# A change to a kernel

A Trainium2 kernel in raw Bass. Each change is traced through the code before it is run; then its result is given, and at the end why.

## The kernel

This version passes the check below. Parts that the changes do not touch are left out, as marked.

~~~python
import concourse.bass as bass
from concourse import mybir
from contextlib import ExitStack
INPUTS = ['x', 'src', 'dst', 'edge_attr_3', 'L0_gnn_W1', 'L0_gnn_b1', 'L0_gnn_W2',
          'L0_mix_Wq', 'L0_mix_Wk', 'L0_mix_Wv', 'L0_mix_Wo', 'L0_mix_bo', 'L0_mix_ln1_g', 'L0_mix_ln1_b',
          'L0_mix_W1', 'L0_mix_b1', 'L0_mix_W2', 'L0_mix_b2', 'L0_mix_ln2_g', 'L0_mix_ln2_b',
          'L0_ffn_gate_w', 'L0_ffn_gate_b', 'L0_ffn_w1', 'L0_ffn_b1', 'L0_ffn_w2', 'L0_ffn_b2',
          'L0_ffn_gamma', 'L0_ffn_beta']
def build(nc, x, src, dst, edge_attr, gnn_W1, gnn_b1, gnn_W2,
          Wq, Wk, Wv, Wo, bo, ln1_g, ln1_b, W1, b1, W2, b2, ln2_g, ln2_b,
          gate_w, gate_b, ew1, eb1, ew2, eb2, gamma, beta, out):
    f32, f32r, bf16, i32 = mybir.dt.float32, mybir.dt.float32r, mybir.dt.bfloat16, mybir.dt.int32
    ALU, ACT, AX = mybir.AluOpType, mybir.ActivationFunctionType, mybir.AxisListType
    ds = bass.ds
    N, D = x.shape
    T = 125
    NT = N // T
    GT = 5
    NG = NT // GT
# ... lines 20 to 29 left out
    ET = 125
# ... lines 31 to 41 left out
    EA = 3
    NE, F = ew1.shape[0], ew1.shape[2]
    NFE = F // 128
    SL = 128
    MT = (2 * N + NE * (SL - 1)) // SL
# ... lines 47 to 53 left out
    slot_in = dram("slot_in", (MT * SL, D), f32)
    slot_out = dram("slot_out", (MT * SL, D), f32)
    with ExitStack() as ctx:
        def sb(name, shape, dt=f32):
            return ctx.enter_context(nc.sbuf_tensor(name, shape, dt))
        def pb(name, shape, dt=f32):
            return ctx.enter_context(nc.psum_tensor(name, shape, dt))
        def sem(name):
            return ctx.enter_context(nc.semaphore(name))
        X = sb("X", [T, NT * D])
        agg = sb("agg", [T, NT * D])
# ... lines 65 to 83 left out
        hn = sb("hn", [T, GT, D])
        es = sb("es", [T, GT, D])
        qe = sb("qe", [T, GT, D])
        TT = sb("TT", [128, KD, GT * T])
        QT = sb("QT", [128, KD, GT * T])
        V5 = sb("V5", [T, GT, KD, 129])
# ... lines 90 to 93 left out
        mv5 = sb("mv5", [T, GT, 2])
        std5 = sb("std5", [T, GT])
        mvA = sb("mvA", [T, NT, 2])
        stdA = sb("stdA", [T, NT])
        rstd_t = sb("rstd_t", [T, NT])
        st5b = sb("st5b", [T, GT, 6])
        mv5b = sb("mv5b", [T, GT, 2])
        std5b = sb("std5b", [T, GT])
        rs5b = sb("rs5b", [T, GT])
# ... lines 103 to 176 left out
        gam_s = sb("gam_s", [T, D])
        bet_s = sb("bet_s", [T, D])
# ... lines 179 to 196 left out
        ejf = sb("ejf", [1, MT])
        ej_row = sb("ej_row", [1, MT], i32)
        pos1f = sb("pos1f", [T, NT])
# ... lines 200 to 207 stand in the diff
        W2e = [W2_s[:, NFE * i:NFE * i + NFE, :] for i in range(2)] + [
            SC[:, 2 * KD * F + NFE * D * i:2 * KD * F + NFE * D * (i + 1)].rearrange("p (c d) -> p c d", d=D) for i in range(2)]
        b1e = [sb(f"b1e{i}", [128, NFE]) for i in range(XB)]
        b2e = [sb(f"b2e{i}", [128, D])[:, :] for i in range(2)] + [eT[:, i, 0:D] for i in range(2)]
        xs = [sb(f"xs{i}", [128, D])[:, :] for i in range(2)] + [TT[:, i, 0:D] for i in range(2)]
# ... lines 213 to 218 stand in the diff
        x_in = [sem(f"x_in{i}") for i in range(NG)]
        gw_in, par_in, dst_in, br_in, late_in = sem("gw_in"), sem("par_in"), sem("dst_in"), sem("br_in"), sem("late_in")
# ... lines 221 to 227 stand in the diff
        base_step, bc_ready, bc_cp = sem("base_step"), sem("bc_ready"), sem("bc_cp")
        t_step, t_idx, rows_in, t_cast, t_T, t_cp, a_split, rounds_done = (sem(n) for n in (
            "t_step", "t_idx", "rows_in", "t_cast", "t_T", "t_cp", "a_split", "rounds_done"))
        a_out = [sem(f"a_out{i}") for i in range(2)]
        st_ready, e_done, z_done, r_done, lo_done, oh_done, s_done, acc_done = (sem(n) for n in (
            "st_ready", "e_done", "z_done", "r_done", "lo_done", "oh_done", "s_done", "acc_done"))
        g_in = [sem(f"g_in{i}") for i in range(PG * ST)]
        at_in = [sem(f"at_in{i}") for i in range(PG)]
        settle_pool, settle_dve, settle_act, settle_pe = (sem(f"settle_{n}") for n in ("pool", "dve", "act", "pe"))
        lnc_done = sem("lnc_done")
        ring_full, ring_act, row_full, row_dve = (sem(n) for n in ("ring_full", "ring_act", "row_full", "row_dve"))
        hn_done = sem("hn_done")
        wA_in, wQ_in, wF_in = sem("wA_in"), sem("wQ_in"), sem("wF_in")
        a_stat, a_aggr, a_mv, a_std, a_rstd = (sem(n) for n in ("a_stat", "a_aggr", "a_mv", "a_std", "a_rstd"))
        b_stat, b_aggr, b_std, b_rstd = (sem(n) for n in ("b_stat", "b_aggr", "b_std", "b_rstd"))
        l_init, k_max, m_new, nb_done, cd_done, m_cp, corr_done = (sem(n) for n in (
            "l_init", "k_max", "m_new", "nb_done", "cd_done", "m_cp", "corr_done"))
        cn_done, rk_done = sem("cn_done"), sem("rk_done")
        q_max, q_exp, q_sum, q_rec, q_norm = (sem(n) for n in ("q_max", "q_exp", "q_sum", "q_rec", "q_norm"))
# ... lines 247 to 253 stand in the diff
            "fi_in", "f_u", "f_stat", "f_aggr", "f_std", "f_rstd", "f_n", "out_done", "fp_cp"))
        def tile(buf, t, n=1):
            return buf[:, ds(t * D, n * D)]
        RING_GA, RING_GB = 2 * GT + 4, 3 * GT + 2 * NF
        ROW_GA, ROW_GB = GT + 2, 3 * GT
        RING_A, RING_L = NT, NG * RING_GA + 1 + NG * RING_GB
# ... lines 260 to 262 left out
        HN_L = 3 * NT
# ... lines 264 to 268 left out
        RING_B, ROW_B = RING_M + 1, ROW_M + GT + KD
# ... lines 270 to 281 left out
        def pe_edges(ge, group, s, first=False):
# ... lines 283 to 293 left out
        def dve_low(ge, s):
            for k in range(2):
                nc.vector.wait_ge(r_done, ge * 2 + (k + 1))
                nc.vector.scalar_tensor_tensor(zl[:, k, :], z[:, k, :], 0.0, zr[:, s, k, :].bitcast(f32), ALU.max, ALU.subtract).then_inc(lo_done, 1)
        def dve_acc(ge, reg):
# ... lines 299 to 301 left out
            nc.vector.tensor_tensor(part, sum_bank[0:T, 0:D], part, ALU.add).then_inc(acc_done, 1)
# ... lines 303 to 309 left out
        def dve_edges(e, ge, group, s, first=False, last=False):
# ... lines 311 to 314 left out
            for k in range(2):
# ... lines 316 to 318 left out
                nc.vector.tensor_tensor(z[:, k, :], edge_bank[k][0:ET, :],
                                        G[:, ST * s + 2 * k:ST * s + 2 * k + 2, :].rearrange("p j d -> p (j d)"),
                                        ALU.add).then_inc(z_done, 1)
# ... lines 322 to 342 left out
        def sp_attr(ge, e, s, first=False):
# ... lines 344 to 366 left out
        def dve_tables_b(r):
# ... lines 368 to 372 left out
            rows = attr_rows.rearrange("p (c e a) -> p c a e", e=ET, a=EA)
# ... lines 374 to 434 left out
        def _(sp):
# ... lines 436 to 459 left out
            sp.dma_start(gw_s[:, :, :], gate_w.rearrange("(k p) e -> p k e", p=128)).then_inc(late_in, 16)
            sp.dma_start(gb_s[:, :], gate_b.unsqueeze(0).to_broadcast([T, NE])).then_inc(late_in, 16)
            sp.dma_start(gam_s[:, :], gamma.unsqueeze(0).to_broadcast([T, D])).then_inc(late_in, 16)
            sp.dma_start(bet_s[:, :], beta.unsqueeze(0).to_broadcast([T, D])).then_inc(late_in, 16)
# ... lines 464 to 468 left out
            for i in range(8):
                sp.dma_start(slot_in.rearrange("(a i p) d -> i p a d", i=8, p=128)[i],
                             zerob[:, :].unsqueeze(1).to_broadcast([128, MT // 8, D])).then_inc(slots_zero, 16)
# ... lines 472 to 488 left out
            with sp.Fori(0, NG) as g:
                for j in range(GT):
                    sp.wait_ge(row_dve, g * GT + j + 2)
                    sp.dma_start(P_d[ds((g * GT + j) * T, T), :], es[:, j, :]).then_inc(p_out[j], 16)
            sp.wait_ge(xcopied, NT + GT)
            sp.dma_start(xn_d.rearrange("(t p) d -> p t d", p=T), X[:, :].rearrange("p (t d) -> p t d", d=D)).then_inc(xn_out, 16)
# ... lines 495 to 516 left out
            with sp.Fori(EG_LAST + 1, NEG) as g:
# ... lines 518 to 520 left out
            with sp.Fori(0, NG) as g:
                sp.wait_ge(row_dve, g * (2 * GT) + ROW_C + 1)
                sp.dma_start(es[:, :, :], xn_d[ds(g * GT * T, GT * T), :].rearrange("(t p) d -> p t d", p=T)).then_inc(c_in, 16)
                sp.dma_start(qe[:, :, :], x[ds(g * GT * T, GT * T), :].rearrange("(t p) d -> p t d", p=T)).then_inc(c_in, 16)
            def store_tile(m, s):
                sp.dma_start(slot_out[ds(m * SL, SL), :], yo[s][:, :]).then_inc(yo_out[s], 16)
            def expert_tile(m, s, first=False):
                ex = sp.value_load(ej_row[0:1, ds(m, 1)], min_val=0, max_val=NE - 1)
                if not first:
                    sp.wait_ge(row_dve, m + (ROW_E + 2 - XB))
                    store_tile(m - XB, s % 2)
                load(xs[s], slot_in[ds(m * SL, SL), :], xs_in[s])
                load(W1e[s], ew1[ds(ex, 1)].rearrange("o (k p) f -> p (o k) f", p=128), w1_in[s])
                load(b1e[s][:, :], eb1[ds(ex, 1), :].rearrange("o (p c) -> p (o c)", c=NFE), w1_in[s])
# ... lines 535 to 541 stand in the diff
                for s in range(XB):
                    expert_tile(i * XB + s, s)
            for s in range(XB):
                sp.wait_ge(row_dve, MT + (ROW_E + 2 - XB + s))
# ... lines 546 to 553 stand in the diff
            for t, v in ((ident, 0.0), (identb, 0.0), (headmask, 1.0), (tri, 1.0)):
                pool.memset(t[:, :], v).then_inc(cdep, 1)
            pool.memset(ones[:, :], 1.0).then_inc(consts, 1)
            pool.memset(onesb[:, :], 1.0).then_inc(consts, 1)
            pool.memset(epsc[:, :], EPS).then_inc(consts, 1)
            pool.memset(V5[:, :, :, 128:129], 1.0).then_inc(consts, 1)
# ... lines 560 to 583 left out
            pool.memset(agg[:, :], 0.0).then_inc(consts, 1)
# ... lines 585 to 588 left out
            for q in range(4):
                for j in range(3):
                    for h in range(KD):
                        o = 32 * q + 9 * j
                        pool.tensor_copy(WS[:, h, q, o:o + 9].rearrange("p (i c) -> p i c", c=EA),
                                         wparts[:, j, h, 0:EA].unsqueeze(1).to_broadcast([128, 3, EA])).then_inc(ws_done, 1)
                        pool.tensor_copy(WS[:, h, q, 32 * q + 27 + j:32 * q + 28 + j], wparts[:, j, h, EA:EA + 1]).then_inc(ws_done, 1)
            for j in range(GT):
                pool.wait_ge(p_out[j], 16 * NG + 16)
            pool.wait_ge(t_cp, 5)
            pool_edges(0)
# ... lines 600 to 637 stand in the diff
            act.sem_inc(xcopied, GT)
            act.wait_ge(wT_T, 1)
            act.activation(W1T[:, :, :].rearrange("p k d -> p (k d)"), bank[6][:, :], ACT.Copy).then_inc(wT_cp, 1)
            for i in range(2):
                act.wait_ge(wT_T, 2 + i)
                act.activation(W2T[:, 2 * i:2 * i + 2, :].rearrange("p k d -> p (k d)"), bank[7 if i == 0 else 5][:, :], ACT.Copy).then_inc(wT_cp, 1)
            def std(to, var, s):
                act.activation(to, var, ACT.Sqrt, bias=epsc[0:T, :]).then_inc(s, 1)
# ... lines 646 to 649 left out
                                         bias=shift(k), scale=gain(k))
                ins.then_inc(ring_act, 1)
            def copy_tile(u, loc, to, w, parts=128):
# ... lines 653 to 661 stand in the diff
                    act.activation(tile(X, g * GT + j), hn[:, j, :], ACT.Copy).then_inc(xcopied, 1)
                    copy_tile(g * GT + j, j, TT[:, :, j * T:(j + 1) * T], T)
            act.wait_ge(ws_done, 49)
            act.activation(Wst[:, :], bank[5][:, :].bitcast(bf16), ACT.Copy).then_inc(wT_cp, 1)
# ... lines 666 to 674 left out
            with act.Fori(0, L) as l:
                act.wait_ge(ring_act, l * RING_L + (RING_A + 1))
                act.sem_inc(settle_act, 1)
                act.activation(lnc[:, :], lnp[:, ds(l * 8, 8)], ACT.Copy).then_inc(lnc_done, 1)
                act.activation(b1c[:, :], b1_s[:, ds(l * NF, NF)], ACT.Copy).then_inc(lnc_done, 1)
                act.wait_ge(lnc_done, l * 2 + 2)
                act.sem_inc(settle_act, 1)
                def ln_col(w, k):
                    return lnc[:, 2 * w + k:2 * w + k + 1]
                act.wait_ge(a_mv, l * NG + NG)
                std(stdA[:, :], mvA[:, :, 1], a_std)
                both(l * EG_L + EG_FIRST)
                def normalised(u, loc):
                    for j in range(GT):
                        features(u + j, loc + j, j, lambda k: ln_col(0, k), lambda k: ln_col(1, k))
# ... lines 690 to 704 left out
                def q_softmax(r, n):
                    act.wait_ge(row_dve, r + GT + 1)
                    act.sem_inc(settle_act, 1)
                    act.activation(qe[:, :, :], qe[:, :, :], ACT.Exp, scale=SCALE).then_inc(q_exp, 1)
# ... lines 709 to 713 left out
                def second(g, last=False):
                    n0, u0 = l * NT + g * GT, l * RING_L + g * RING_GB + (RING_A + RING_B)
# ... lines 716 to 719 left out
                    act.wait_ge(b_aggr, n0 + GT)
# ... lines 721 to 742 left out
            with act.Fori(EG_LAST, NEG) as e:
                both(e)
            more_rounds(act, act_tables, lambda r: both(r * NEG), lambda e, ge: both(ge), lambda r: both(r * NEG + (NEG - 1)))
            with act.Fori(0, NG) as g:
# ... lines 747 to 756 left out
                std(std5[:, :], mv5[:, :, 1], c_std)
                for j in range(GT):
                    act.wait_ge(hn_done, g * GT + (HN_C + j + 1))
                    copy_tile(pt0 + 2 * GT + j, 2 * GT + j, TT[:, :, j * T:(j + 1) * T], T)
                act.activation(tile(agg, g * GT, GT), hn[:, :, :].rearrange("p j d -> p (j d)"), ACT.Copy).then_inc(c_zcp, 1)
# ... lines 762 to 771 stand in the diff
            def hidden(u, s):
                act.wait_ge(ring_full, u + 1)
# ... lines 774 to 783 left out
            with act.Fori(0, MT // XB - 1) as i:
# ... lines 785 to 788 left out
            with act.Fori(0, NG) as g:
                act.wait_ge(f_aggr, g * GT + GT)
                std(std5b[:, :], mv5b[:, :, 1], f_std)
        @block.tensor
        def _(pe):
            pe.sem_inc(s_done, 2)
            pe.sem_inc(cn_done, 1)
# ... lines 796 to 819 left out
            def tile_T(u, loc, rows, parts=T):
                to = slot(u, loc)
# ... lines 822 to 824 left out
            def row(u, loc, products, cols=D, parts=T):
                to = row_slot(u, loc)
# ... lines 827 to 830 left out
            with pe.Fori(0, NG) as g:
                for j in range(GT):
                    pe.wait_ge(hn_done, g * GT + j + 1)
# ... lines 834 to 854 left out
            with pe.Fori(0, L) as l:
# ... lines 856 to 858 left out
                def normalised(h, u, loc):
                    for j in range(GT):
                        pe.wait_ge(hn_done, h + j + 1)
                        tile_T(u + j, loc + j, hn[:, j, :])
                normalised(l * HN_L + NT, l * RING_L + RING_A, 0)
                with pe.Fori(0, NG) as g:
# ... lines 865 to 867 left out
                    for pc, (a, b) in enumerate(PC):
                        for h in range(KD):
                            loc = 2 * pc + h
                            pe.wait_ge(ring_act, u0 + 1)
                            to = slot(u0 + loc, loc)
# ... lines 873 to 879 left out
                    for pc, (a, b) in enumerate(PC):
                        for j in range(a, b):
                            loc = 4 + j
                            pe.wait_ge(ring_act, u0 + (2 * pc + 3))
                            to = slot(u0 + loc, loc)
# ... lines 885 to 888 left out
                    for pc, (a, b) in enumerate(PC):
                        to = row_slot(r0 + GT + pc, GT + pc)
# ... lines 891 to 906 left out
                to = slot(uM, 0)
# ... lines 908 to 918 left out
                def second(g, last=False):
                    n0, h0 = l * NG + g, l * HN_L + g * (2 * GT) + (2 * NT + GT)
# ... lines 921 to 935 left out
                    for f in range(NF):
                        for pc, (a, b) in enumerate(PC):
                            loc = 2 * GT + 2 * f + pc
                            pe.wait_ge(ring_act, u0 + GT + b + 1)
                            to = slot(u0 + loc, loc)
# ... lines 941 to 961 left out
            def pe_first(r):
                pe.wait_ge(t_cp, r * 5 + 5)
                pe.sem_inc(settle_pe, 1)
# ... lines 965 to 969 left out
            pe.wait_ge(late_in, 64)
            with pe.Fori(0, NG) as g:
# ... lines 972 to 981 left out
                for j in range(GT):
                    pe.wait_ge(hn_done, g * GT + (HN_C + j + 1))
# ... lines 984 to 1009 left out
            def expert_tile(m, mi, s, first=False, last=False):
                u = m * 2 + (RING_E + 1)
                pe.wait_ge(ring_act, u + 1 if first else u)
# ... lines 1013 to 1015 left out
                if not first:
# ... lines 1017 to 1021 left out
            expert_tile(0, 0, 0, first=True)
            with pe.Fori(0, MT // XB - 1) as i:
# ... lines 1024 to 1030 left out
        @block.vector
        def _(dve):
            dve.sem_inc(z_done, 4)
# ... lines 1034 to 1040 stand in the diff
            for j in range(GT):
                dve.sem_inc(p_out[j], 16)
            chain = [0]
# ... lines 1044 to 1050 left out
            dve.tensor_reduce(hl[:, 0:EC], dt, AX.X, ALU.max)
            link(dve.tensor_reduce(hl[:, EC:2 * EC], dt, AX.X, ALU.min))
            link(dve.tensor_tensor(above, hl[:, :].unsqueeze(2).to_broadcast([EP, 2 * EC, NT - 1]),
                                   thr[:, :].unsqueeze(1).to_broadcast([EP, 2 * EC, NT - 1]), ALU.is_ge))
            link(dve.tensor_reduce(hlb[:, :], above, AX.X, ALU.add))
            link(dve.scalar_tensor_tensor(hlb[:, 0:EC], hlb[:, 0:EC], 1.0, hlb[:, EC:2 * EC], ALU.add, ALU.subtract))
            dve.tensor_tensor(spread, ident[0:EP, 0:EP].unsqueeze(1).to_broadcast([EP, 2 * EC, EP]),
                              hlb[:, :].unsqueeze(2).to_broadcast([EP, 2 * EC, EP]), ALU.mult).then_inc(bc_ready, 1)
# ... lines 1059 to 1063 left out
            dve.tensor_tensor(w4r[:, :, :], w4[:, :, :], wparts[:, 0, :, :], ALU.subtract).then_inc(wparts_done, 1)
# ... lines 1065 to 1067 left out
            dve.tensor_tensor(wparts[:, 2, :, :], w4r[:, :, :], wparts[:, 1, :, :], ALU.subtract).then_inc(wparts_done, 1)
# ... lines 1069 to 1071 left out
            dve.tensor_tensor(browr[:, :], browf[:, :], bparts[:, 0, :], ALU.subtract).then_inc(brp_done, 1)
# ... lines 1073 to 1075 left out
            dve.tensor_tensor(bparts[:, 2, :], browr[:, :], bparts[:, 1, :], ALU.subtract).then_inc(brp_done, 1)
# ... lines 1077 to 1081 left out
            link(dve.tensor_tensor_scan(cum[:, :], n_bc, n_bc, 0.0, ALU.add, ALU.max))
            dve.tensor_scalar(rjunk[:, :], thr2[:, :], cum[0:1, NS - 1:NS], None, ALU.is_lt, ALU.add, accum_out=rcnt[:, :])
            link(dve.tensor_tensor(junk, n_bc, cum[:, :], ALU.subtract))
            dve.tensor_copy(rounds_i[:, :], rcnt[:, :]).then_inc(rounds_done, 1)
            link(dve.tensor_tensor(junk, junk, lo_bc, ALU.add))
            dve.memset(dg[:, NS - 1:NS], 0.0)
            link(dve.tensor_tensor(dg[:, 0:NS - 1], junk[:, 1:NS], junk[:, 0:NS - 1], ALU.subtract))
            dve_tables_a(0)
            def aggregate(s_stat, s_aggr, n, st, mv):
                for j in range(GT):
                    dve.wait_ge(s_stat, n + j + 1)
                    dve.sem_inc(settle_dve, 1)
                    dve.bn_aggr(mv[:, j, :], st[:, j, :]).then_inc(s_aggr, 1)
            def stats(rows, s_stat, s_aggr, n, st, mv):
                dve.sem_inc(settle_dve, 1)
# ... lines 1097 to 1121 stand in the diff
                dve_edges(e * PG + s, group * PG + s, group, s, first=first, last=last)
            def both(e, group, first=False, last=False):
                for s in range(PG):
                    edges(e, group, s, first=first and s == 0, last=last and s == PG - 1)
            for e in range(EG_FIRST):
                both(e, e, first=e == 0)
            dve.wait_ge(xcopied, NT + GT)
            for i in range(2):
                dve.wait_ge(a_out[i], AC // 2 * 48)
# ... lines 1131 to 1137 stand in the diff
                both(l * EG_L + EG_FIRST, l * EG_L + EG_FIRST)
                dve.memset(ctxS[:, :, :], 0.0).then_inc(l_init, 1)
# ... lines 1140 to 1149 stand in the diff
                def first(g, after):
                    eg = l * EG_L + g + (EG_FIRST + EG_A)
                    u0, r0, q0 = l * RING_L + g * RING_GA + (RING_A + GT), l * ROW_L + g * ROW_GA + ROW_A, l * (2 * NG) + g * 2
                    for pc, (a, b) in enumerate(PC):
                        for h in range(KD):
                            loc = 2 * pc + h
                            dve.wait_ge(ring_full, u0 + loc + 1)
                            dve.reduce_max(pm[:, h:h + 1], RING[loc % 3][:, 0:(b - a) * T], axis=AX.X).then_inc(k_max, 1)
# ... lines 1158 to 1162 left out
                        dve.tensor_scalar(nb[:, pc, :], mN[:, :], -SCALE, None, ALU.mult).then_inc(nb_done, 1)
                        dve.wait_ge(nb_done, q0 + pc + 1)
                        dve.scalar_tensor_tensor(cdiff[:, pc, :], mO[:, :], SCALE, nb[:, pc, :], ALU.mult, ALU.add).then_inc(cd_done, 1)
                        dve.wait_ge(cd_done, q0 + pc + 1)
                        dve.tensor_copy(mO[:, :], mN[:, :]).then_inc(m_cp, 1)
                        for j in range(a, b):
                            dve.wait_ge(row_full, r0 + j + 1)
                            dve.tensor_copy(V5[:, j, :, 0:128], ROW[j % 2][0:T, 0:D].rearrange("p (k n) -> p k n", k=KD)).then_inc(row_dve, 1)
                    edges(eg, eg, 0)
                    dve.wait_ge(row_full, r0 + GT)
                    dve.sem_inc(settle_dve, 1)
# ... lines 1174 to 1189 left out
                def queries(r, rloc, n):
                    for j in range(GT):
                        q_ps = heads(ROW[(rloc + j) % 2][0:T, 0:D])
                        dve.wait_ge(row_full, r + j + 1)
                        dve.reduce_max(qm[:, j, :], q_ps, axis=AX.X).then_inc(q_max, 1)
                        dve.wait_ge(q_max, n * GT + j + 1)
                        dve.tensor_tensor(heads(qe[:, j, :]), q_ps, per_head(qm[:, j, :]), ALU.subtract).then_inc(row_dve, 1)
                def q_softmax(n):
                    dve.wait_ge(q_exp, n + 1)
                    dve.reduce_sum(qs[:, :, :].rearrange("p j h -> p (j h)"), all_heads, axis=AX.X).then_inc(q_sum, 1)
                    dve.wait_ge(q_sum, n + 1)
                    dve.reciprocal(qr[:, :, :], qs[:, :, :]).then_inc(q_rec, 1)
                    dve.wait_ge(q_rec, n + 1)
                    dve.tensor_tensor(all_heads, all_heads, qr[:, :, :].rearrange("p j h -> p (j h)").unsqueeze(2).to_broadcast([T, GT * H, DH]),
                                      ALU.mult).then_inc(q_norm, 1)
                rM, eM = l * ROW_L + (ROW_A + ROW_M), l * EG_L + (EG_FIRST + EG_M)
                dve.wait_ge(row_dve, rM + 1)
                dve.reciprocal(rk[:, :], ctxS[:, :, 128]).then_inc(rk_done, 1)
                dve.tensor_tensor(ctxN[:, :, :], ctxS[:, :, 0:128], headmask[:, :].unsqueeze(1).to_broadcast([128, KD, 128]),
                                  ALU.mult).then_inc(cn_done, 1)
# ... lines 1210 to 1214 left out
                for h in range(KD):
                    dve.wait_ge(row_full, rM + (GT + h + 1))
                    dve.tensor_scalar(M_s[:, h, :], ROW[(GT + h) % 2][:, 0:D], rk[:, h:h + 1], None, ALU.mult).then_inc(row_dve, 1)
                def second(g, last=False):
                    n0, lg = l * NT + g * GT, l * NG + g
# ... lines 1220 to 1224 left out
                    def with_stats(write, written, s_stat, s_aggr, n, st, mv):
                        def stat(j):
                            dve.wait_ge(row_dve, written(j))
                            dve.sem_inc(settle_dve, 1)
                            dve.bn_stats(st[:, j, :], tile(X, g * GT + j)).then_inc(s_stat, 1)
# ... lines 1230 to 1235 left out
                    def residual(j, loc):
                        dve.wait_ge(row_full, r0 + loc + 1)
                        dve.tensor_tensor(tile(X, g * GT + j), ROW[loc % 2][0:T, 0:D], tile(X, g * GT + j), ALU.add).then_inc(row_dve, 1)
                    with_stats(lambda j: residual(j, j), lambda j: r0 + j + 2, b_stat, b_aggr, n0, st5b, mv5b)
                    dve.wait_ge(b_std, lg + 1)
                    dve.reciprocal(rs5b[:, :], std5b[:, :]).then_inc(b_rstd, 1)
                    dve.wait_ge(b_rstd, lg + 1)
                    dve.wait_ge(b_aggr, n0 + GT)
                    for j in range(GT):
                        dve.tensor_scalar(hn[:, j, :], tile(X, g * GT + j), mv5b[:, j, 0:1], rs5b[:, j:j + 1],
                                          ALU.subtract, ALU.mult).then_inc(hn_done, 1)
                    step(0)
                    step(1)
                    if not last:
                        dve.wait_ge(ring_full, u0 + 2 * GT)
                        dve.sem_inc(settle_dve, 1)
                        normalised(g + 1)
# ... lines 1253 to 1258 left out
                    def output(j):
                        if j % 2:
                            step(6 + j // 2)
                        if j == 1 and not last:
# ... lines 1263 to 1269 stand in the diff
            for e in range(EG_LAST, NEG):
                both(e, e, last=e == NEG - 1)
            dve_acc(NPAIR - 1, block_of(NPAIR - 1))
# ... lines 1273 to 1279 left out
            more_rounds(dve, tables, lambda r: both(0, r * NEG, first=True), lambda e, ge: both(e, ge), dve_last)
            dve.wait_ge(late_in, 64)
            with dve.Fori(0, NG) as g:
                r0 = g * (2 * GT) + ROW_C
                dve.tensor_copy(hn[:, :, :].rearrange("p j d -> p (j d)"), tile(agg, g * GT, GT)).then_inc(c_agg, 1)
# ... lines 1285 to 1290 left out
                dve.reciprocal(rn[:, :], nrm[:, :]).then_inc(c_rn, 1)
                dve.wait_ge(c_rn, g * 2 + 2)
                dve.wait_ge(c_in, g * 32 + 32)
                for j in range(GT):
                    dve.scalar_tensor_tensor(HL[:, j, :], HL[:, j, :], rn[:, j:j + 1], qe[:, j, :], ALU.mult, ALU.add).then_inc(c_y, 1)
                for j in range(GT):
                    dve.wait_ge(c_y, g * (2 * GT) + j + 1)
                    dve.tensor_tensor(tile(X, g * GT + j), HL[:, j, :], tile(X, g * GT + j), ALU.add).then_inc(c_y, 1)
# ... lines 1299 to 1301 left out
                dve.reciprocal(rs5b[:, :], std5[:, :]).then_inc(c_rstd, 1)
                dve.wait_ge(c_rstd, g + 1)
                for j in range(GT):
                    dve.tensor_scalar(hn[:, j, :], tile(X, g * GT + j), mv5[:, j, 0:1], rs5b[:, j:j + 1],
                                      ALU.subtract, ALU.mult).then_inc(hn_done, 1)
                for j in range(GT):
                    dve.wait_ge(row_full, r0 + GT + j + 1)
                    dve.tensor_tensor(LG[:, ds((g * GT + j) * NE, NE)], ROW[(GT + j) % 2][0:T, 0:NE], gb_s[:, :], ALU.add).then_inc(row_dve, 1)
# ... lines 1310 to 1328 left out
            dve.tensor_tensor(e21[:, :], m2[:, :], m1[:, :], ALU.subtract).then_inc(r_mask, 1)
            dve.tensor_tensor(mask, sel1, sel2, ALU.add).then_inc(r_mask, 1)
# ... lines 1331 to 1340 left out
            then(dve.tensor_tensor(nge, cumt[:, NT - 1, :].unsqueeze(2).to_broadcast([T, NE, NT]),
                                   thr3[:, :].unsqueeze(1).to_broadcast([T, NE, NT]), ALU.is_gt))
            then(dve.tensor_reduce(te[:, :], nge, AX.X, ALU.add))
            then(dve.tensor_tensor_scan(ce[:, :], onee[:, 0:NE], te[:, :], 0.0, ALU.mult, ALU.add))
            then(dve.tensor_tensor(ste[:, :], ce[:, :], te[:, :], ALU.subtract))
            then(dve.tensor_scalar(ste[:, :], ste[:, :], float(SL), None, ALU.mult))
            then(dve.tensor_tensor(slotp, tiles3(RING[0]), cumt, ALU.add))
            then(dve.tensor_tensor(slotp, slotp, tot, ALU.subtract))
            then(dve.tensor_tensor(slotp, slotp, per_expert(ste[:, :]), ALU.add))
            for sel, posf, pos in ((sel1, pos1f, pos1), (sel2, pos2f, pos2)):
                then(dve.tensor_tensor(rtmp, sel, slotp, ALU.mult))
                then(dve.tensor_reduce(posf[:, :], rtmp, AX.X, ALU.add))
                dve.tensor_copy(pos[:, :], posf[:, :]).then_inc(r_pos, 1)
            then(dve.tensor_tensor(ejc, ce[0:1, :].unsqueeze(1).to_broadcast([1, MT, NE]),
                                   jt[0:1, :].unsqueeze(2).to_broadcast([1, MT, NE]), ALU.is_le))
            then(dve.tensor_reduce(ejf[:, :], ejc, AX.X, ALU.add))
            dve.tensor_scalar(ej_row[:, :], ejf[:, :], float(NE - 1), None, ALU.min).then_inc(r_pos, 1)
            with dve.Fori(0, MT // XB) as i:
                for s in range(XB):
                    dve.wait_ge(row_full, i * XB + (s + ROW_E + 1))
# ... lines 1361 to 1388 stand in the diff
    from concourse.bass_utils import run_bass_kernel_spmd
    nc = bacc.Bacc("TRN2", target_bir_lowering=False, num_devices=1)
# ... lines 1391 to 1399 left out
~~~

## The check

Each version is built for the chip and then run in the instruction-level simulator with its race detector on. The run must end, and the outputs must be finite and agree with the reference within bounds. A version can fail by a data race, a semaphore race, a deadlock, NaN or inf, wrong values, a read of memory that it has not written, or a refusal by the build. The simulator fills memory that was never written with NaN and refuses most reads of bytes that still belong to an earlier tile.

## Change 1, to the kernel above

~~~diff
--- before.py
+++ after.py
@@ -200,8 +200,8 @@
         pos2f = sb("pos2f", [T, NT])
         pos1 = sb("pos1", [T, NT], i32)
         pos2 = sb("pos2", [T, NT], i32)
-        ps1 = sb("ps1", [T, GT], i32)
-        ps2 = sb("ps2", [T, GT], i32)
+        ps1, ps2 = ([sb(f"ps{k}_{i}", [T, GT], i32) for i in range(2)] for k in (1, 2))
+        ZS = [hn, V5[:, :, :, :].rearrange("p j k n -> p (j k n)")[:, 0:GT * D].rearrange("p (j d) -> p j d", d=D)]
         XB = 4
         W1e = [W1_s[:, :, F * i:F * i + F] for i in range(2)] + [
             SC[:, KD * F * i:KD * F * (i + 1)].rearrange("p (k f) -> p k f", f=F) for i in range(2)]
@@ -213,6 +213,7 @@
         xT = [sb(f"xT{i}", [128, KD, SL]) for i in range(2)]
         hT = [QT[:, i, 0:NFE * SL].rearrange("p (c n) -> p c n", n=SL) for i in range(2)]
         yo = [sb(f"yo{i}", [128, D]) for i in range(2)]
+        fo = ZS[1]
         u5 = SC[0:T, 0:GT * D].rearrange("p (j d) -> p j d", d=D)
         zerob = yo[0]
         browf, browr = (xT[i][0:2 * L, :, :].rearrange("p k n -> p (k n)") for i in range(2))
@@ -221,7 +222,7 @@
         consts, cdep, wparts_done, ws_done, wT_T, wT_cp = (sem(n) for n in ("consts", "cdep", "wparts_done", "ws_done", "wT_T", "wT_cp"))
         brp_done, brow_out, brow_z = sem("brp_done"), sem("brow_out"), sem("brow_z")
         pid_done, r_mask = sem("pid_done"), sem("r_mask")
-        pstat, paggr, pstd, prstd, xcopied = (sem(n) for n in ("pstat", "paggr", "pstd", "prstd", "xcopied"))
+        pstat, paggr, p_mv, pstd, prstd, xcopied = (sem(n) for n in ("pstat", "paggr", "p_mv", "pstd", "prstd", "xcopied"))
         p_out = [sem(f"p_out{i}") for i in range(GT)]
         xn_out, arest_out, slots_zero = sem("xn_out"), sem("arest_out"), sem("slots_zero")
         zmade = sem("zmade")
@@ -247,7 +248,8 @@
         c_in, c_agg, c_ss, c_nrm, c_rn, c_y, c_stat, c_aggr, c_std, c_rstd, c_zcp = (sem(n) for n in (
             "c_in", "c_agg", "c_ss", "c_nrm", "c_rn", "c_y", "c_stat", "c_aggr", "c_std", "c_rstd", "c_zcp"))
         r_step, r_exp, r_rank, r_pos, r_thr = (sem(n) for n in ("r_step", "r_exp", "r_rank", "r_pos", "r_thr"))
-        zs_cp, zs_free, ps_cp, sc_out = sem("zs_cp"), sem("zs_free"), sem("ps_cp"), sem("sc_out")
+        xb_done, zs_cp, zs_free, ps_cp = sem("xb_done"), sem("zs_cp"), sem("zs_free"), sem("ps_cp")
+        sc_out = [sem(f"sc_out{i}") for i in range(2)]
         xs_in, w1_in, w2_in = ([sem(f"{n}_in{i}") for i in range(XB)] for n in ("xs", "w1", "w2"))
         yo_out = [sem(f"yo_out{i}") for i in range(2)]
         fi_in, f_u, f_stat, f_aggr, f_std, f_rstd, f_n, out_done, fp_cp = (sem(n) for n in (
@@ -535,7 +537,8 @@
                 load(W2e[s], ew2[ds(ex, 1)].rearrange("o (p c) d -> p (o c) d", c=NFE), w2_in[s])
                 load(b2e[s], eb2[ds(ex, 1), :].to_broadcast([128, D]), w2_in[s])
             sp.wait_ge(r_pos, 3)
-            sp.wait_ge(sc_out, 2 * NT * 16)
+            for s in range(2):
+                sp.wait_ge(sc_out[s], (NG + 1 - s) // 2 * (2 * GT * 16))
             for s in range(XB):
                 expert_tile(s, s, first=True)
             with sp.Fori(1, MT // XB) as i:
@@ -546,8 +549,8 @@
                 store_tile(MT - XB + s, s % 2)
             with sp.Fori(0, NG) as g:
                 for j in range(GT):
-                    sp.wait_ge(f_n, g * (4 * GT) + 4 * j + 4)
-                    sp.dma_start(out[ds((g * GT + j) * T, T), :], u5[:, j, :]).then_inc(out_done, 16)
+                    sp.wait_ge(f_n, g * (2 * GT) + (GT + j + 2))
+                    sp.dma_start(out[ds((g * GT + j) * T, T), :], fo[:, j, :]).then_inc(out_done, 16)
             sp.wait_ge(out_done, NT * 16 + 16)
         @block.gpsimd
         def _(pool):
@@ -600,38 +603,51 @@
             more_rounds(pool, pool_tables_a, pool_edges, None, lambda r: None)
             pool.wait_ge(r_pos, 2)
             pool.wait_ge(slots_zero, 8 * 16)
-            pool.sem_inc(zs_free, 1)
-            with pool.Fori(0, NG) as g:
-                pool.tensor_copy(ps1[:, :], pos1[:, ds(g * GT, GT)]).then_inc(ps_cp, 1)
-                pool.tensor_copy(ps2[:, :], pos2[:, ds(g * GT, GT)]).then_inc(ps_cp, 1)
-                v = pool.snap(g * 2 + 2)
+            pool.sem_inc(zs_free, 2)
+            def scatter(g, s, i=None, first=False):
+                for pos, to in ((pos1, ps1[s]), (pos2, ps2[s])):
+                    pool.tensor_copy(to[:, :], pos[:, ds(g * GT, GT)]).then_inc(ps_cp, 1)
+                v = pool.snap(g * 2 + 2) if not first else 2
                 pool.wait_ge(ps_cp, v)
                 pool.sem_inc(settle_pool, 1)
-                v = pool.snap(g + 1)
+                v = pool.snap(g + 1) if not first else 1
                 pool.wait_ge(zs_cp, v)
                 pool.sem_inc(settle_pool, 1)
                 for j in range(GT):
-                    for p in (ps1, ps2):
-                        pool.indirect_dma_start(slot_in[:, :], bass.IndirectOffsetOnAxis(ap=p[:, j:j + 1], axis=0),
-                                                hn[:, j, :], None).then_inc(sc_out, 16)
-                v = pool.snap(g * (2 * GT * 16) + 2 * GT * 16)
-                pool.wait_ge(sc_out, v)
-                pool.sem_inc(zs_free, 1)
+                    for to in (ps1[s], ps2[s]):
+                        pool.indirect_dma_start(slot_in[:, :], bass.IndirectOffsetOnAxis(ap=to[:, j:j + 1], axis=0),
+                                                ZS[s][:, j, :], None).then_inc(sc_out[s], 16)
+                if not first:
+                    v = pool.snap((i + 1) * (2 * GT * 16))
+                    pool.wait_ge(sc_out[1 - s], v)
+                    pool.sem_inc(zs_free, 1)
+            scatter(0, 0, first=True)
+            with pool.Fori(0, NG // 2) as i:
+                scatter(i * 2 + 1, 1, i)
+                scatter(i * 2 + 2, 0, i)
+            pool.wait_ge(late_in, 64)
+            pool.tensor_tensor(X[:, :].rearrange("p (t d) -> p t d", d=D), X[:, :].rearrange("p (t d) -> p t d", d=D),
+                               bet_s[:, :].unsqueeze(1).to_broadcast([T, NT, D]), ALU.add).then_inc(xb_done, 1)
+            for s in range(2):
+                pool.wait_ge(sc_out[s], (NG + 1 - s) // 2 * (2 * GT * 16))
             for s in range(2):
                 pool.wait_ge(yo_out[s], MT // 2 * 16 + 16)
             with pool.Fori(0, NG) as g:
-                v = pool.snap(g + 1)
-                pool.wait_ge(f_rstd, v)
+                v = pool.snap(g * (2 * GT) + 2)
+                pool.wait_ge(f_u, v)
                 pool.sem_inc(settle_pool, 1)
-                pool.tensor_copy(ps1[:, :], pos1[:, ds(g * GT, GT)]).then_inc(fp_cp, 1)
-                pool.tensor_copy(ps2[:, :], pos2[:, ds(g * GT, GT)]).then_inc(fp_cp, 1)
+                for pos, to in ((pos1, ps1[0]), (pos2, ps2[0])):
+                    pool.tensor_copy(to[:, :], pos[:, ds(g * GT, GT)]).then_inc(fp_cp, 1)
                 v = pool.snap(g * 2 + 2)
                 pool.wait_ge(fp_cp, v)
                 pool.sem_inc(settle_pool, 1)
                 for j in range(GT):
-                    for p, rows in ((ps1, es), (ps2, qe)):
+                    v = pool.snap(g * (2 * GT) + 2 * j + 2)
+                    pool.wait_ge(f_u, v)
+                    pool.sem_inc(settle_pool, 1)
+                    for to, rows in ((ps1[0], es), (ps2[0], qe)):
                         pool.indirect_dma_start(rows[:, j, :], None, slot_out[:, :],
-                                                bass.IndirectOffsetOnAxis(ap=p[:, j:j + 1], axis=0)).then_inc(fi_in, 16)
+                                                bass.IndirectOffsetOnAxis(ap=to[:, j:j + 1], axis=0)).then_inc(fi_in, 16)
         @block.scalar
         def _(act):
             act.sem_inc(ring_act, 1)
@@ -653,9 +669,9 @@
                 act.wait_ge(ring_full, u + 1)
                 act.activation(to, RING[loc % 3][0:parts, 0:256].rearrange("p (k n) -> p k n", k=KD)[:, :, 0:w], ACT.Copy).then_inc(ring_act, 1)
             act.wait_ge(consts, 16)
+            act.wait_ge(p_mv, NG)
+            std(stdA[:, :], mvA[:, :, 1], pstd)
             with act.Fori(0, NG) as g:
-                act.wait_ge(paggr, g * GT + GT)
-                std(std5[:, :], mv5[:, :, 1], pstd)
                 for j in range(GT):
                     act.wait_ge(hn_done, g * GT + j + 1)
                     act.sem_inc(settle_act, 1)
@@ -762,10 +778,14 @@
             act.wait_ge(r_mask, 1)
             act.activation(e21[:, :], e21[:, :], ACT.Exp).then_inc(r_exp, 1)
             act.wait_ge(c_zcp, NG)
-            with act.Fori(0, NG) as g:
+            def staged(g, s):
                 act.wait_ge(zs_free, g + 1)
                 act.sem_inc(settle_act, 1)
-                act.activation(hn[:, :, :].rearrange("p j d -> p (j d)"), tile(agg, g * GT, GT), ACT.Copy).then_inc(zs_cp, 1)
+                act.activation(ZS[s][:, :, :].rearrange("p j d -> p (j d)"), tile(agg, g * GT, GT), ACT.Copy).then_inc(zs_cp, 1)
+            with act.Fori(0, NG // 2) as i:
+                for s in range(2):
+                    staged(i * 2 + s, s)
+            staged(NG - 1, 0)
             def slots_T(u, s):
                 act.wait_ge(ring_full, u + 1)
                 act.activation(xT[s][:, :, :], RING[0][:, 0:KD * SL].rearrange("p (k n) -> p k n", k=KD), ACT.Copy).then_inc(ring_act, 1)
@@ -1034,7 +1054,8 @@
             dve.sem_inc(acc_done, 1)
             dve.sem_inc(lo_done, 2)
             dve.sem_inc(row_dve, 1)
-            dve.sem_inc(f_rstd, 1)
+            dve.sem_inc(f_u, 2 * GT)
+            dve.sem_inc(f_n, 1)
             dve.sem_inc(out_done, 16)
             for i in range(2):
                 dve.sem_inc(yo_out[i], 16)
@@ -1097,25 +1118,36 @@
                 for j in range(GT):
                     dve.bn_stats(st[:, j, :], rows(j)).then_inc(s_stat, 1)
                 aggregate(s_stat, s_aggr, n, st, mv)
-            def keep_stats(g, l):
-                dve.wait_ge(a_aggr, l * NT + g * GT + GT)
-                dve.sem_inc(settle_dve, 1)
-                dve.tensor_copy(mvA[:, ds(g * GT, GT), :], mv5[:, :, :]).then_inc(a_mv, 1)
             for g in range(NG):
                 dve.wait_ge(x_in[g], 16)
+            def keep_stats(g, n, s_aggr, s_mv):
+                dve.wait_ge(s_aggr, n + GT)
+                dve.sem_inc(settle_dve, 1)
+                dve.tensor_copy(mvA[:, ds(g * GT, GT), :], mv5[:, :, :]).then_inc(s_mv, 1)
             with dve.Fori(0, NG) as g:
                 stats(lambda j: tile(X, g * GT + j), pstat, paggr, g * GT, st5, mv5)
-                dve.wait_ge(pstd, g + 1)
-                dve.reciprocal(rs5b[:, :], std5[:, :]).then_inc(prstd, 1)
-                dve.wait_ge(prstd, g + 1)
-                for j in range(GT):
-                    dve.wait_ge(xcopied, g * GT + j + 1)
-                    dve.tensor_scalar(hn[:, j, :], tile(X, g * GT + j), mv5[:, j, 0:1], rs5b[:, j:j + 1],
+                keep_stats(g, g * GT, paggr, p_mv)
+            dve.wait_ge(pstd, 1)
+            dve.reciprocal(rstd_t[:, :], stdA[:, :]).then_inc(prstd, 1)
+            dve.wait_ge(prstd, 1)
+            dve.sem_inc(settle_dve, 1)
+            def normalised(g):
+                for j in range(GT):
+                    dve.tensor_scalar(hn[:, j, :], tile(X, g * GT + j), mvA[:, ds(g * GT + j, 1), 0], rstd_t[:, ds(g * GT + j, 1)],
                                       ALU.subtract, ALU.mult).then_inc(hn_done, 1)
-                for j in range(GT):
+            def projections(g, js):
+                for j in js:
                     dve.wait_ge(row_full, g * GT + j + 1)
                     dve.wait_ge(p_out[j], g * 16 + 16)
                     dve.tensor_copy(es[:, j, :], ROW[j % 2][0:T, 0:D]).then_inc(row_dve, 1)
+            normalised(0)
+            with dve.Fori(0, NG - 1) as g:
+                projections(g, (0, 1))
+                dve.wait_ge(xcopied, g * GT + 2 * GT)
+                dve.sem_inc(settle_dve, 1)
+                normalised(g + 1)
+                projections(g, (2, 3, 4))
+            projections(NG - 1, range(GT))
             dve_tables_b(0)
             dve.wait_ge(t_cp, 5)
             def edges(e, group, s, first=False, last=False):
@@ -1131,7 +1163,7 @@
             dve.wait_ge(xn_out, 16)
             with dve.Fori(0, NG) as g:
                 stats(lambda j: tile(X, g * GT + j), a_stat, a_aggr, g * GT, st5, mv5)
-                keep_stats(g, 0)
+                keep_stats(g, g * GT, a_aggr, a_mv)
             with dve.Fori(0, L) as l:
                 dve.wait_ge(a_std, l + 1)
                 dve.reciprocal(rstd_t[:, :], stdA[:, :]).then_inc(a_rstd, 1)
@@ -1140,10 +1172,6 @@
                 dve.memset(mO[:, :], LOW).then_inc(l_init, 1)
                 dve.wait_ge(a_rstd, l + 1)
                 dve.sem_inc(settle_dve, 1)
-                def normalised(g):
-                    for j in range(GT):
-                        dve.tensor_scalar(hn[:, j, :], tile(X, g * GT + j), mvA[:, ds(g * GT + j, 1), 0], rstd_t[:, ds(g * GT + j, 1)],
-                                          ALU.subtract, ALU.mult).then_inc(hn_done, 1)
                 normalised(0)
                 dve.wait_ge(l_init, l * 2 + 2)
                 dve.sem_inc(settle_dve, 1)
@@ -1263,7 +1291,7 @@
                             q_softmax(lg + 1)
                         residual(j, rF + j)
                     with_stats(output, lambda j: r0 + rF + j + 2, a_stat, a_aggr, n0 + NT, st5, mv5)
-                    keep_stats(g, l + 1)
+                    keep_stats(g, n0 + NT, a_aggr, a_mv)
                 with dve.Fori(0, NG - 1) as g:
                     second(g)
                 second(NG - 1, last=True)
@@ -1361,28 +1389,29 @@
                     dve.wait_ge(w2_in[s], i * 32 + 32)
                     dve.wait_ge(yo_out[s % 2], i * (XB // 2 * 16) + (s // 2 * 16 + 16))
                     dve.tensor_tensor(yo[s % 2][:, :], ROW[s % 2][:, 0:D], b2e[s], ALU.add).then_inc(row_dve, 1)
+            dve.wait_ge(xb_done, 1)
             with dve.Fori(0, NG) as g:
                 dve.wait_ge(fi_in, g * (2 * GT * 16) + 2 * GT * 16)
-                dve.wait_ge(out_done, g * (GT * 16) + 16)
+                dve.wait_ge(f_n, g * (2 * GT) + 1)
+                dve.sem_inc(settle_dve, 1)
                 for j in range(GT):
                     dve.scalar_tensor_tensor(u5[:, j, :], es[:, j, :], w1t[:, ds(g * GT + j, 1)], tile(agg, g * GT + j), ALU.mult, ALU.add).then_inc(f_u, 1)
-                for j in range(GT):
-                    dve.wait_ge(f_u, g * (2 * GT) + j + 1)
+                    dve.wait_ge(f_u, g * (2 * GT) + 2 * GT + 2 * j + 1)
+                    dve.sem_inc(settle_dve, 1)
                     dve.scalar_tensor_tensor(u5[:, j, :], qe[:, j, :], w2t[:, ds(g * GT + j, 1)], u5[:, j, :], ALU.mult, ALU.add).then_inc(f_u, 1)
-                dve.wait_ge(f_u, g * (2 * GT) + 2 * GT)
+                dve.wait_ge(f_u, g * (2 * GT) + 4 * GT)
                 stats(lambda j: u5[:, j, :], f_stat, f_aggr, g * GT, st5b, mv5b)
                 dve.wait_ge(f_std, g + 1)
                 dve.reciprocal(rs5b[:, :], std5b[:, :]).then_inc(f_rstd, 1)
-                dve.wait_ge(f_rstd, g + 2)
+                dve.wait_ge(f_rstd, g + 1)
                 dve.wait_ge(f_aggr, g * GT + GT)
-                for j in range(GT):
-                    dve.tensor_scalar(u5[:, j, :], u5[:, j, :], mv5b[:, j, 0:1], rs5b[:, j:j + 1], ALU.subtract, ALU.mult).then_inc(f_n, 1)
-                    dve.wait_ge(f_n, g * (4 * GT) + 4 * j + 1)
-                    dve.tensor_tensor(u5[:, j, :], u5[:, j, :], gam_s[:, :], ALU.mult).then_inc(f_n, 1)
-                    dve.wait_ge(f_n, g * (4 * GT) + 4 * j + 2)
-                    dve.tensor_tensor(u5[:, j, :], u5[:, j, :], bet_s[:, :], ALU.add).then_inc(f_n, 1)
-                    dve.wait_ge(f_n, g * (4 * GT) + 4 * j + 3)
-                    dve.tensor_tensor(u5[:, j, :], u5[:, j, :], tile(X, g * GT + j), ALU.add).then_inc(f_n, 1)
+                dve.wait_ge(out_done, g * (GT * 16) + 16)
+                for j in range(GT):
+                    dve.scalar_tensor_tensor(u5[:, j, :], u5[:, j, :], mv5b[:, j, 0:1], gam_s[:, :], ALU.subtract, ALU.mult).then_inc(f_n, 1)
+                for j in range(GT):
+                    dve.wait_ge(f_n, g * (2 * GT) + j + 2)
+                    dve.sem_inc(settle_dve, 1)
+                    dve.scalar_tensor_tensor(fo[:, j, :], u5[:, j, :], rs5b[:, j:j + 1], tile(X, g * GT + j), ALU.mult, ALU.add).then_inc(f_n, 1)
 def kernel(**inputs):
     import numpy as np
     import concourse.bacc as bacc
~~~

### Trace

1. Hunks in order.
- Index tiles: `ps1`, `ps2` become lists of two; `ZS` is `hn` plus a flat view of `V5`.
- `fo = ZS[1]` is added.
- Semaphores: `p_mv`, `xb_done` and `sc_out[0..1]` are new; the single `sc_out` goes.
- SP: waits on both `sc_out`; output is stored from `fo` at new `f_n` counts.
- Pool: double-buffered scatter, `X += bet_s`, and per-tile gathers gated by `f_u`.
- ACT: one `std` over `mvA` in the prologue; `staged` copies alternate between the `ZS` slots.
- DVE start: `f_u` +10, `f_n` +1, `f_rstd` no longer seeded.
- DVE prologue: all statistics first, then `normalised(g+1)` inside the projections of g.
- `keep_stats` takes an explicit count and semaphores.
- DVE tail: two fused instructions replace four.

2. `ZS[1]` shape. `V5` is f32 `[T, GT, KD, 129]`. The 128-wide pieces for `D` columns give D = KD*128, so the flat row has GT*(D+KD) elements and the slice `0:GT*D` fits. The merge `(j k n)` is contiguous and dim 0 is still the partition, as the Trainium skill's SBUF page requires. The ones column is overwritten, but V5's printed writers and its layer role lie before the scatter phase. `staged(0)` and `staged(1)` wait on `zs_free`, which Pool raises only after `r_pos` 2, behind the layers. Closed for printed uses.

3. Parity. `scatter(0,0)` is followed by pairs 2i+1, 2i+2 for i < NG//2, and ACT ends with `staged(NG - 1, 0)`. Is NG odd? N = 625*NG, and the zeroing of `slot_in` by eighths needs MT, which is (1250*NG + 127*NE)//128, to be a multiple of 8; XB also divides it. With NE=8, NG=5 gives 7266//128 = 56, which fits; NG=4 gives 47, NG=6 gives 66, NG=8 gives 86. With NE=4, NG=7 gives 72, while 4, 6 and 8 give 43, 62 and 82. N and NE are not printed, so this is support for an odd NG, not proof. NG=5 is used below.

4. Scatter by hand. `zs_free` starts at 2, so `staged(0)` and `staged(1)` run. `scatter(0)` waits `zs_cp` 1 and raises `sc_out[0]` to 160. `scatter(1)`, i=0, copies `ps*[1]`, waits `ps_cp` 4 and `zs_cp` 2, issues, then waits `sc_out[0]` ≥ 160 and makes `zs_free` 3. `staged(2)` needs 3 and rewrites `hn`, whose ten DMAs have landed. `scatter(2)` rewrites `ps*[0]` after the same wait, issues on slot 0, then waits `sc_out[1]` ≥ 160 and makes `zs_free` 4, which frees V5 for `staged(3)`. At i=1 `scatter(3)` waits `sc_out[0]` 320, `scatter(4)` waits `sc_out[1]` 320. Final counts are 3*160 and 2*160, equal to `(NG + 1 - s) // 2 * 160`. Can another DMA fill a wait early? Slot 0's next batch issues only after its previous batch was waited for, so each threshold is the exact total issued so far. No cycle: each `zs_free` increment depends only on earlier batches.

5. `X += bet_s` on Pool. Both operands are SBUF f32, so a GpSimd add is legal. `late_in` 64 covers the four loads, `bet_s` included. X's phase-C writers and readers on DVE precede `r_pos`, which Pool waited for. DVE's next X read is behind `xb_done` 1. SP's `xn_d` store ended long before (`xn_out`). Closed.

6. Gather loop. DVE seeds `f_u` with 10. For g=0, Pool's waits 2, 4, ..., 10 pass; `yo_out` has drained the expert stores. For g=1 it waits 12 before rewriting `ps*[0]`: that count means DVE finished both j=0 instructions of g=0, which follow `fi_in` ≥ 160, so every earlier gather has finished with its indices. The j wait 10+2j+2 means `es[:, j]` and `qe[:, j]` were both consumed. For g=4, j=4 it waits 50, the seed plus four full groups. Could a g=1 gather satisfy the g=0 `fi_in` wait? It is issued only after DVE passed that wait.

7. DVE tail. Within g, the second multiply waits `f_u` 10g+10+2j+1: seed 10, 10g earlier, 2j finished in the group, and the first multiply of j. Statistics wait 10g+20, all ten. `f_rstd` is unseeded and waits g+1, consistent. The old `out_done` guard on `u5` has gone; the output DMA now reads `fo`, and `u5`'s last reader is the DVE instruction writing `fo`. Its reuse waits `f_n` 10g+1, seed plus g full groups. That also protects `mv5b` and `rs5b`.

8. `fo`. `f_n` 10g+j+2 means the j-th first-stage write is done. SP waits 10g+7+j, which is 1+10g+5+(j+1), the j-th `fo` write. DVE waits `out_done` 80g+16 before rewriting: seed 16 plus five stores per earlier group. The first write to V5 storage follows `fi_in`, whose DMAs Pool issued after both final `sc_out` waits. Algebra: (u−mean)*gamma*rstd + (X+beta), equal to the old result.

9. Prologue statistics. Each trip fills `mv5` and, after `paggr` 5g+5, copies it to `mvA`, with `p_mv` +1. ACT waits `p_mv` 5, writes `stdA`, `pstd` 1; DVE's reciprocal writes `rstd_t` and waits `prstd` 1. The statistics loop waits for nothing from ACT, so there is no cycle. Raw X is still intact, since ACT's copy into X follows `hn_done`. Later `stdA` is rewritten after `a_mv`, behind this reciprocal.

10. Hazard on `hn`. At loop g=0 DVE does projections 0 and 1, waits `xcopied` 10 (seed 5 plus five copies), then overwrites all of `hn`. ACT's reads are covered. Have PE's transposes of `hn` finished? ACT's copy of j=4 follows `copy_tile` of j=3, so transposes 0 to 3 are done. For j=4 the evidence is `row_full` 2, if PE does all five transposes before its rows. The loop head `for j in range(GT): pe.wait_ge(hn_done, g * GT + j + 1)` is printed, but its continuation is left out. A split into two loops matches `normalised` on PE; MATMULs finish in program order by the tensor page, so `row_full` then closes it. If rows were interleaved, j=4 would be exposed.

11. Hazard on `TT`. Can ACT overwrite TT for g+1 while rows 2 to 4 of g read it? ACT waits for `ring_full` of the g+1 transpose, which PE issues after its g rows in program order. Closed. The ROW banks still pair by j%2; rows 2 to 4 wait for `row_dve`, and DVE reaches their projections without needing PE to start g+1. At g=3 `xcopied` 25 is reached before `normalised(4)`, and the final projections need nothing new. `es` is still guarded by `p_out`, and SP's `row_dve` order is unchanged.

12. Remaining counts. `keep_stats(g, n0 + NT, ...)` equals (l+1)*NT + g*GT, as before. `normalised` is defined earlier in the same DVE function, so its later calls resolve. Added space is two small index tiles, with three more semaphores.

13. Weighing. Every printed count closes, and no deadlock or unwritten read appears. The riskiest access is DVE's early rewrite of `hn[:, 4, :]` in `normalised(g + 1)`, closed by `row_full` 5g+2 with PE's in-order matmuls under the two-loop layout; odd NG is the other assumption. Forecast: the version passes.

Verdict before the run: it passes the check (chance of passing: 83 in 100).

### Result

The version passed the check.

## Why change 1 passed

A near version failed with a semaphore race:

~~~text
SemaphoreRace: Pool (I-1518) waits for semaphore $223 sc_out >= 160, which can be met by Pool (I-1428) (incremented it to 16), Pool (I-1431) (incremented it to 32), Pool (I-1434) (incremented it to 48), Pool (I-1437) (incremented it to 64), Pool (I-1440) (incremented it to 80), Pool (I-1443) (incremented it to 96), Pool (I-1446) (incremented it to 112), Pool (I-1449) (incremented it to 128), Pool (I-1452) (incremented it to 144), Pool (I-1455) (incremented it to 160) and also by Pool (I-1487) (incremented it to 176), Pool (I-1490) (incremented it to 192), Pool (I-1493) (incremented it to 208), Pool (I-1496) (incremented it to 224), Pool (I-1499) (incremented it to 240), Pool (I-1502) (increm [cut]
~~~

From that version to this one (the hunks that bear on the fault; 4 others are left out):

~~~diff
--- before.py
+++ after.py
@@ -249,5 +249,6 @@
             "c_in", "c_agg", "c_ss", "c_nrm", "c_rn", "c_y", "c_stat", "c_aggr", "c_std", "c_rstd", "c_zcp"))
         r_step, r_exp, r_rank, r_pos, r_thr = (sem(n) for n in ("r_step", "r_exp", "r_rank", "r_pos", "r_thr"))
-        xb_done, zs_cp, zs_free, ps_cp, sc_out = sem("xb_done"), sem("zs_cp"), sem("zs_free"), sem("ps_cp"), sem("sc_out")
+        xb_done, zs_cp, zs_free, ps_cp = sem("xb_done"), sem("zs_cp"), sem("zs_free"), sem("ps_cp")
+        sc_out = [sem(f"sc_out{i}") for i in range(2)]
         xs_in, w1_in, w2_in = ([sem(f"{n}_in{i}") for i in range(XB)] for n in ("xs", "w1", "w2"))
         yo_out = [sem(f"yo_out{i}") for i in range(2)]
@@ -537,5 +538,6 @@
                 load(b2e[s], eb2[ds(ex, 1), :].to_broadcast([128, D]), w2_in[s])
             sp.wait_ge(r_pos, 3)
-            sp.wait_ge(sc_out, 2 * NT * 16)
+            for s in range(2):
+                sp.wait_ge(sc_out[s], (NG + 1 - s) // 2 * (2 * GT * 16))
             for s in range(XB):
                 expert_tile(s, s, first=True)
@@ -603,5 +605,5 @@
             pool.wait_ge(slots_zero, 8 * 16)
             pool.sem_inc(zs_free, 2)
-            def scatter(g, s, first=False):
+            def scatter(g, s, i=None, first=False):
                 for pos, to in ((pos1, ps1[s]), (pos2, ps2[s])):
                     pool.tensor_copy(to[:, :], pos[:, ds(g * GT, GT)]).then_inc(ps_cp, 1)
@@ -615,17 +617,18 @@
                     for to in (ps1[s], ps2[s]):
                         pool.indirect_dma_start(slot_in[:, :], bass.IndirectOffsetOnAxis(ap=to[:, j:j + 1], axis=0),
-                                                ZS[s][:, j, :], None).then_inc(sc_out, 16)
+                                                ZS[s][:, j, :], None).then_inc(sc_out[s], 16)
                 if not first:
-                    v = pool.snap(g * (2 * GT * 16))
-                    pool.wait_ge(sc_out, v)
+                    v = pool.snap((i + 1) * (2 * GT * 16))
+                    pool.wait_ge(sc_out[1 - s], v)
                     pool.sem_inc(zs_free, 1)
             scatter(0, 0, first=True)
             with pool.Fori(0, NG // 2) as i:
-                scatter(i * 2 + 1, 1)
-                scatter(i * 2 + 2, 0)
+                scatter(i * 2 + 1, 1, i)
+                scatter(i * 2 + 2, 0, i)
             pool.wait_ge(late_in, 64)
             pool.tensor_tensor(X[:, :].rearrange("p (t d) -> p t d", d=D), X[:, :].rearrange("p (t d) -> p t d", d=D),
                                bet_s[:, :].unsqueeze(1).to_broadcast([T, NT, D]), ALU.add).then_inc(xb_done, 1)
-            pool.wait_ge(sc_out, NT * 2 * 16)
+            for s in range(2):
+                pool.wait_ge(sc_out[s], (NG + 1 - s) // 2 * (2 * GT * 16))
             for s in range(2):
                 pool.wait_ge(yo_out[s], MT // 2 * 16 + 16)
~~~

The pass could most easily have broken where two scatter batches are now in flight. `scatter(1, 1)` issues its ten DMAs and then waits for batch 0, so that `zs_free` lets ACT refill `hn`.

The near version counted both batches on one `sc_out` and waited for `g * (2 * GT * 16)`, which is 160 at g = 1. Its message names that wait (I-1518). The ten increments I-1428 to I-1455 bring the count to 160, but I-1487 and those after it, most likely batch 1, can also meet it. Reaching 160 therefore does not show that batch 0 has landed.

This version increments `sc_out[s]` and waits on `sc_out[1 - s]` for `(i + 1) * (2 * GT * 16)`. Slot 0 gets its second batch only after its first was waited for, so 160, 320 and the final totals are always everything issued on that semaphore.

The rule comes from the message. The Trainium skill's DMA page agrees: two DMAs in flight on one semaphore can pass a wait early, so each in-flight slot needs its own. The kernel before the change also used one `sc_out`, but it waited for the full `g * (2 * GT * 16) + 2 * GT * 16` before issuing more. The message says nothing about the `f_n` edits.

On a chip. No chip run of this version is shown, and a pass in the simulator leaves that open.

The trace in hindsight. The forecast was right. Step 4 decided it: it asked whether another DMA could fill a wait early and closed that with the per-slot totals 160 and 320, the very point where the near version failed. Step 13 ranked the rewrite of `hn[:, 4, :]` as riskier, but no run shows a fault there.

Step 3's odd NG was support, not proof. The result settles it: with an even NG, `scatter(i * 2 + 2, 0, i)` would index `pos1` past its last column. Its value 5 remains a guess. Steps 10 and 11 rested on left-out PE lines; step 10 said so, while step 11 took "after its g rows in program order" without a printed line. The pass supports both in the simulator only.

To carry over. When a DMA stage becomes double-buffered, check whether the next batch is issued before the wait for the earlier one, with nothing that orders its increments after the earlier batch's. If so, a wait for the earlier batch alone needs each slot to have its own semaphore, on which every increment that a wait does not count is ordered after that wait or after the increments it counts.
